# A change to a kernel

A Trainium2 kernel in raw Bass. Each change is traced through the code before it is run; then its result is given, and at the end why.

## The inputs

From the reference program:

~~~python
kernel_name = 'mk_macaron_d4_jaxref_r8_22bfd1'
~~~

The reference program's inputs, by name, type and shape:

~~~text
L0_attn_x: float32 [4, 1024, 128]
L0_attn_qkv_w: float32 [128, 384]
L0_attn_qkv_b: float32 [384]
L0_attn_out_w: float32 [128, 128]
L0_attn_out_b: float32 [128]
L0_attn_g_attn: float32 [128]
L0_attn_b_attn: float32 [128]
L0_attn_g1: float32 [128]
L0_attn_b1: float32 [128]
L0_attn_g2: float32 [128]
L0_attn_b2: float32 [128]
L0_attn_w_ctx: float32 [128, 128]
L0_attn_w_x: float32 [128, 128]
L0_attn_b_inl: float32 [128]
L0_attn_ff_w1: float32 [128, 512]
L0_attn_ff_b1: float32 [512]
L0_attn_ff_w2: float32 [512, 128]
L0_attn_ff_b2: float32 [128]
L0_ffn_w_gate: float32 [352, 128]
L0_ffn_w_up: float32 [352, 128]
L0_ffn_w_down: float32 [128, 352]
L1_attn_W_qkv: float32 [128, 384]
L1_attn_b_qkv: float32 [384]
L1_attn_W_out: float32 [128, 128]
L1_attn_b_out: float32 [128]
L1_ffn_gate_w: float32 [8, 128]
L1_ffn_gate_up_proj: float32 [8, 1024, 128]
L1_ffn_down_proj: float32 [8, 128, 512]
L2_attn_W_qkv: float32 [128, 384]
L2_attn_W_out: float32 [128, 128]
L2_ffn_shared_w1: float32 [512, 128]
L2_ffn_shared_w2: float32 [128, 512]
L2_ffn_experts_w1: float32 [8, 512, 128]
L2_ffn_experts_w2: float32 [8, 128, 512]
L2_ffn_gate_w: float32 [8, 128]
L3_attn_Wq: float32 [128, 128]
L3_attn_Wk: float32 [128, 128]
L3_attn_Wv: float32 [128, 128]
L3_attn_Wo: float32 [128, 128]
L3_ffn_w1_w: float32 [512, 128]
L3_ffn_w1_s: float32 [512]
L3_ffn_w2_w: float32 [512, 128]
L3_ffn_w2_s: float32 [512]
L3_ffn_h1_w: float32 [512, 512]
L3_ffn_h1_s: float32 [512]
L3_ffn_h2_w: float32 [512, 512]
L3_ffn_h2_s: float32 [512]
L3_ffn_w3_w: float32 [128, 512]
L3_ffn_w3_s: float32 [128]
~~~

## The kernel

This version passes the check below. Parts that the changes do not touch are left out, as marked.

~~~python
from contextlib import ExitStack, contextmanager
import numpy as np
import concourse.bass as bass
from concourse import mybir
F32 = mybir.dt.float32
BF16 = mybir.dt.bfloat16
U32 = mybir.dt.uint32
F32R = mybir.dt.float32r
ALU = mybir.AluOpType
ACT = mybir.ActivationFunctionType
AX = mybir.AxisListType
P = 128
# ... lines 13 to 15 left out
CW = CT * P
# ... lines 17 to 23 left out
    def sem(self, name):
        s = self.stack.enter_context(self.nc.semaphore(f"{self.name}_{name}"))
        self.sems.append(s)
        return s
    def sb(self, name, shape, dt=F32):
        return self.stack.enter_context(self.nc.sbuf_tensor(f"{self.name}_{name}", shape, dt))
# ... lines 30 to 45 left out
        self.eng, self.sem, self.at = eng, sem, 0
    def start(self, value):
        self.base, self.at = value, 0
# ... lines 49 to 66 left out
        mm = pe.matmul(out, lhs[i].bitcast(F32R), rhs[j].bitcast(F32R), start=start and k == 0, stop=stop and k == 2)
# ... lines 68 to 70 left out
class Front:
# ... lines 72 to 92 left out
    def power(self, p, c, u):
        p.wait_ge(self.s_mv, c + 1)
        p.tensor_tensor(self.ve[:, u, :], self.mv[:, u, :, 1], self.g.eps[:, 0:CT], ALU.add).then_inc(self.s_ve, 1)
        p.wait_ge(self.s_ve, c + 1)
        p.tensor_tensor(self.rstd[:, u, :], self.ve[:, u, :], self.g.mhalf[:, 0:CT], ALU.pow).then_inc(self.s_rstd, 1)
# ... lines 98 to 112 left out
    def copy(self, a, c, u, scale=1.0, bias=0.0):
        a.wait_ge(self.s_turned, c + 3)
        a.activation(self.xT[:, u, :], self.psT[:], ACT.Identity, bias=bias, scale=scale).then_inc(self.s_copied, 1)
    def ready(self, pe, c):
        pe.wait_ge(self.s_copied, c + 2)
def moe_stage(nc, g, name, w_up, w_down, gate_w, n_exp, gated, shared, loaded, prefetch=None):
    st = Stage(nc, name, prefetch)
    E, FT = 8, 4
# ... lines 121 to 146 left out
        st.sem(n) for n in ("logits", "up", "silu", "h_ready", "down", "summed", "gate_chain", "weights"))
    s_whi, s_wlo, s_xhi, s_xlo = (st.sem(n) for n in ("w_hi", "w_lo", "x_hi", "x_lo"))
    GATE_OPS, DIFF_OPS = 17, 13
    with st.block() as block:
# ... lines 151 to 161 left out
        def _(pe):
# ... lines 163 to 165 left out
            def body(c, u, last):
# ... lines 167 to 172 left out
                def down(i):
# ... lines 174 to 177 left out
                    for k in range(CT):
                        mm = pe.matmul(ps_d[(u * NE + e) % 2][:, k * P:(k + 1) * P], h[:, i % 2, k * P:(k + 1) * P],
                                       w_down[:, e, j, :], start=(j == 0 and k == 0), stop=(j == FT - 1 and k == CT - 1),
                                       skip_group_check=True)
                    mm.then_inc(s_down, 1)
                for i, (e, j) in enumerate(units):
# ... lines 184 to 188 left out
                    for bank, at in ((ps_g, 0), (ps_u, hid))[:2 if gated else 1]:
                        cut = slice(at + j * P, at + (j + 1) * P)
# ... lines 191 to 199 left out
        def _(a):
# ... lines 201 to 204 left out
            def body(c, u, last):
                for i in range(U):
# ... lines 207 to 213 left out
                    if i == 5:
                        a.wait_ge(s_gate, c * GATE_OPS + 1 + DIFF_OPS)
                        a.activation(w1[:], diff[:], ACT.Sigmoid)
                        a.activation(w2[:], diff[:], ACT.Sigmoid, scale=-1.0).then_inc(s_w, 1)
# ... lines 218 to 221 left out
        def _(v):
# ... lines 223 to 261 left out
            def add(c, u, e):
# ... lines 263 to 269 left out
            def body(c, u, last):
                choose(c)
                weighed = False
                for i, (e, j) in enumerate(units):
                    if gated:
                        v.wait_ge(s_silu, c * U + i + 1)
                        v.wait_ge(s_down, c * U + i + 1)
                        v.tensor_tensor(h[:, i % 2, :], s[:, i % 2, :], ps_u[i % 2][:], ALU.mult).then_inc(s_h, 1)
# ... lines 278 to 289 left out
def ffn3_stage(nc, g, name, w, loaded):
    st = Stage(nc, name)
    FT = 4
# ... lines 293 to 296 left out
    scale = w["f3_scale"]
# ... lines 298 to 313 left out
    with st.block() as block:
# ... lines 315 to 326 left out
        def _(pe):
            pe.sem_inc(f.s_turned, 2)
            pe.sem_inc(s_h[1], FT)
            def pair(c, u, j):
# ... lines 331 to 334 left out
                cut = slice(j * P, (j + 1) * P)
                x = (x_hi[:, u, :], x_lo[:, u, :])
                product(pe, pairs[0][:], [half[:, cut] for half in halves["f3_w1"]], x)
                product(pe, pairs[1][:], [half[:, cut] for half in halves["f3_w2"]], x).then_inc(s_up, 1)
# ... lines 339 to 347 left out
            def down(c):
                pe.wait_ge(s_summed, c + 1)
                for k in range(FT):
                    pe.wait_ge(s_h[2], c * FT + k + 1 + FT)
                    for t in range(CT):
                        mm = pe.matmul(ps_d[:, t * P:(t + 1) * P], h[2][:, k, t * P:(t + 1) * P], w3[:, k, :],
                                       start=(k == 0 and t == 0), stop=(k == FT - 1 and t == CT - 1),
                                       skip_group_check=True)
# ... lines 356 to 375 left out
        def _(a):
            a.sem_inc(f.s_copied, 1)
            a.sem_inc(s_h[2], FT)
            def silu(c, j):
                a.wait_ge(s_up, c * FT + j + 1)
                a.wait_ge(s_h[0], c * FT + j + 1)
                a.activation(s[:, j % 2, :], pairs[0][:], ACT.Silu, scale=scale[:, j:j + 1]).then_inc(s_silu, 1)
            def gelu(c, m, j):
                a.wait_ge(s_mid[m], c * FT + j + 1)
                a.activation(h[m + 1][:, j, :], banks[j][:], ACT.Gelu,
                             scale=scale[:, (m + 2) * FT + j:(m + 2) * FT + j + 1]).then_inc(s_h[m + 1], 1)
# ... lines 387 to 404 left out
        def _(v):
# ... lines 406 to 417 left out
            def hidden(c, j):
                v.wait_ge(s_silu, c * FT + j + 1)
                v.scalar_tensor_tensor(h[0][:, j, :], pairs[1][:], scale[:, FT + j:FT + j + 1], s[:, j % 2, :],
                                       ALU.mult, ALU.mult).then_inc(s_h[0], 1)
# ... lines 422 to 436 left out
            def body(c, u, last):
# ... lines 438 to 450 left out
                v.tensor_tensor(y[:], ps_d[:].rearrange("p (t n) -> p t n", n=P),
                                w["f3_s3"].unsqueeze(1).to_broadcast([P, CT, P]), ALU.mult).then_inc(s_y, 1)
                v.wait_ge(s_y, c + 1)
                xt = tile_of(g.x, c * CT, CT)
                v.scalar_tensor_tensor(xt, y[:], 0.5, xt, ALU.mult, ALU.add).then_inc(s_summed, 1)
# ... lines 456 to 460 left out
class Marks(Chain):
# ... lines 462 to 465 left out
    def round(self, b):
        self.start((b + 1) * self.per)
# ... lines 468 to 470 left out
    def wait(self, eng, b, name):
        eng.wait_ge(self.sem, (b + 1) * self.per + self.marks[name])
    def wait_before(self, eng, b, name):
        eng.wait_ge(self.sem, b * self.per + self.marks[name])
def linear_stage(nc, g, name, w, tables, q_scale, floor, loaded):
    st = Stage(nc, name)
# ... lines 477 to 485 left out
        st.ps(n) for n in ("ps_q", "ps_qs", "ps_k", "ps_ks", "ps_v", "ps_kv", "ps_out"))
    s_q, s_k, s_qe, s_ke, s_v, s_kv, s_num, s_out, s_vec, s_ones = (
        st.sem(n) for n in ("q_up", "k_up", "q_exp", "k_exp", "v_copied", "kv_added", "num", "out_up", "vec", "ones"))
# ... lines 489 to 492 left out
    with st.block() as block:
        @block.vector
        def _(v):
# ... lines 496 to 500 left out
            def body(b, last):
                m.round(b)
                for u in range(2):
# ... lines 504 to 513 left out
                    else:
                        m.mark(f"q{u}", v.tensor_scalar(q2[:, u, :], ps_q[:], 0.0, q_scale, ALU.max, ALU.mult))
                    v.wait_ge(s_k, c + 1)
                    if rope:
                        cos, sin = (tables[n][:, u * CT:(u + 1) * CT, :].unsqueeze(2).to_broadcast(wide) for n in ("cos", "sin"))
                        m.then(v.tensor_tensor(heads(k1[:, u, :]), heads(ps_k[:]), cos, ALU.mult))
                        m.then(v.tensor_tensor(heads(k2[:, u, :]), heads(ps_ks[:]), sin, ALU.mult))
                        m.mark(f"k{u}", v.tensor_tensor(k1[:, u, :], k1[:, u, :], k2[:, u, :], ALU.add))
# ... lines 522 to 527 left out
                    m.mark(f"qf{u}", v.scalar_tensor_tensor(qf[:, u, :], qe[:, u, :], 1.0, q2[:, u, :], ALU.min, ALU.add))
                    v.wait_ge(s_ke, c + 1)
                    v.wait_ge(s_kv, c + 1)
                    m.mark(f"kf{u}", v.scalar_tensor_tensor(kf[:, u, :], ke[:, u, :], 1.0, k2[:, u, :], ALU.min, ALU.add))
                v.wait_ge(s_kv, b * 2 + 4)
                m.then(v.tensor_tensor(kv[:], ps_kv[:, 0:P], g.blocks[:], ALU.mult))
                m.mark("cut", v.tensor_scalar(kz[:], g.blocks[:], ps_kv[:, P:P + 1], None, ALU.mult))
                for a in range(2):
# ... lines 536 to 538 left out
                    m.mark(f"o{a}", v.tensor_tensor(oT[:, a, :], ps_q[:], den[:, a, :], ALU.mult))
                for a in range(2):
                    v.wait_ge(s_out, b * 2 + a + 1)
                    xt = tile_of(g.x, (b * 2 + a) * CT, CT)
                    m.mark(f"x{a}", v.tensor_tensor(xt, ps_out[:].rearrange("p (t n) -> p t n", n=P), xt, ALU.add))
# ... lines 544 to 546 left out
        def _(p):
            f.power(p, 0, 0)
            def body(c, u, last):
                if not last:
                    f.power(p, c + 1, 1 - u)
            over_chunks(p, body)
        @block.tensor
        def _(pe):
# ... lines 555 to 559 left out
            def body(b, last):
                for u in range(2):
                    c = b * 2 + u
                    f.ready(pe, c)
                    m.wait(pe, b, "qf0") if u else m.wait_before(pe, b, "o1")
# ... lines 565 to 568 left out
                    m.wait(pe, b, "kf0") if u else m.wait_before(pe, b, "kf1")
                    pe.wait_ge(s_v, c + 1)
                    outs = [(ps_k, "k"), (ps_ks, "ks"), (ps_v, "v")] if rope else [(ps_k, "k"), (ps_v, "v")]
                    for bank, n in outs:
                        for t in range(CT):
                            mm = pe.matmul(bank[:, t * P:(t + 1) * P], f.xT[:, u, t * P:(t + 1) * P], w[n],
                                           start=(t == 0), stop=(t == CT - 1), skip_group_check=True)
# ... lines 576 to 578 left out
                    m.wait(pe, b, f"kf{u}")
# ... lines 580 to 584 left out
                m.wait(pe, b, "cut")
                for a in range(2):
                    if a:
                        m.wait(pe, b, "o0")
                    pe.matmul(ps_q[:], kv[:], qf[:, a, :], start=True, stop=True)
                    pe.matmul(ps_qs[:], kz[:], qf[:, a, :], start=True, stop=True).then_inc(s_num, 1)
                for a in range(2):
                    m.wait(pe, b, f"o{a}")
                    if a:
                        m.wait(pe, b, "x0")
                    for t in range(CT):
                        mm = pe.matmul(ps_out[:, t * P:(t + 1) * P], oT[:, a, t * P:(t + 1) * P], w["out"],
                                       start=(t == 0), stop=(t == CT - 1), skip_group_check=True)
# ... lines 598 to 600 left out
        def _(a):
# ... lines 602 to 605 left out
            def body(b, last):
                for u in range(2):
                    c = b * 2 + u
                    m.wait(a, b, f"q{u}")
                    a.activation(qe[:, u, :], (q1[:, u, :] if rope else ps_q[:]), ACT.Exp, scale=q_scale).then_inc(s_qe, 1)
                    a.wait_ge(s_k, c + 1)
                    a.wait_ge(s_kv, c + 2)
                    a.activation(v1[:, :, 0:P], ps_v[:].rearrange("p (t n) -> p t n", n=P), ACT.Copy).then_inc(s_v, 1)
                    m.wait(a, b, f"k{u}")
# ... lines 615 to 619 left out
BLOCK = 16
# ... lines 621 to 623 left out
class Fp4:
    VEC_OPS = 7
    def __init__(self, st, g, name, blocks):
        self.g, self.nb = g, blocks
        self.amax = st.sb(f"{name}_amax", [P, blocks])
        self.scale = st.sb(f"{name}_scale", [P, blocks])
# ... lines 630 to 636 left out
    def cut(self, ap, rows):
        return ap[0:rows].rearrange("p (b k) -> p b k", k=BLOCK)
    def scales(self, v, src, r, rows=P, nb=None):
        nb = nb or self.nb
        amax, scale, inv = (t[0:rows, 0:nb] for t in (self.amax, self.scale, self.inverse))
        self.mv.round(r)
        v.wait_ge(self.s_out, r + 1)
        self.mv.then(v.tensor_reduce(amax, src, AX.X, ALU.max, apply_absolute_value=True))
        self.mv.then(v.tensor_scalar(scale, amax, 1.0 / 6.0, 1e-12, ALU.mult, ALU.max))
        self.mv.mark("inverse", v.reciprocal(inv, scale))
    def divide(self, p, src, r, rows=P, nb=None):
        nb = nb or self.nb
        self.mv.wait(p, r, "inverse")
        p.wait_ge(self.s_out, r + 1)
        p.tensor_tensor(self.cut(self.v, rows)[:, 0:nb], src,
                        self.inverse[0:rows, 0:nb].unsqueeze(2).to_broadcast([rows, nb, BLOCK]), ALU.mult).then_inc(self.s_pool, 1)
    def round(self, v, r, rows=P, nb=None):
        nb = nb or self.nb
        a, b = self.v[0:rows, 0:nb * BLOCK], self.magic[0:rows, 0:nb * BLOCK]
        v.wait_ge(self.s_pool, r + 1)
        m = self.mv
        m.then(v.tensor_scalar(b.bitcast(U32), a.bitcast(U32), EXPONENT, None, ALU.bitwise_and))
        m.then(v.tensor_scalar(b, b, 1.0, FP4_MAGIC, ALU.max, ALU.mult))
        m.then(v.scalar_tensor_tensor(a, a, BELOW, b, ALU.mult, ALU.add))
        m.mark("rounded", v.tensor_tensor(a, a, b, ALU.subtract))
        assert m.at == self.VEC_OPS
    def back(self, p, dst, r, rows=P, nb=None):
        nb = nb or self.nb
        self.mv.wait(p, r, "rounded")
        q = self.cut(self.v, rows)[:, 0:nb]
        scale = self.scale[0:rows, 0:nb].unsqueeze(2).to_broadcast([rows, nb, BLOCK])
        if len(dst.shape) == 4:
            t = dst.shape[1]
            q = q.rearrange("p (t b) k -> p t b k", t=t)
            scale = self.scale[0:rows, 0:nb].rearrange("p (t b) -> p t b", t=t).unsqueeze(3).to_broadcast([rows, t, nb // t, BLOCK])
        p.tensor_tensor(dst, q, scale, ALU.mult).then_inc(self.s_out, 1)
# ... lines 673 to 675 left out
def ffn0_weights(nc, g, d, w_up, w_down):
    st = Stage(nc, "fp4w")
# ... lines 678 to 687 left out
    with st.block() as block:
# ... lines 689 to 693 left out
        def _(v):
            fp4.on(v)
            v.wait_ge(s_raw, 16 * len(jobs))
            for i, (_, rows, nb) in enumerate(jobs):
                fp4.scales(v, fp4.cut(raw[i], rows), i, rows, nb)
                fp4.round(v, i, rows, nb)
        @block.gpsimd
        def _(p):
            for i, (_, rows, nb) in enumerate(jobs):
                fp4.divide(p, fp4.cut(raw[i], rows), i, rows, nb)
                fp4.back(p, fp4.cut(q[i], rows), i, rows, nb)
        @block.tensor
        def _(pe):
            for i in range(6):
# ... lines 708 to 711 left out
                pe.transpose(bank[i % 2][:, 0:rows], q[i][0:rows, :], g.ident[0:rows, 0:rows]).then_inc(s_turned, 1)
            fp4.wait_done(pe, 6)
            for k, (at, rows) in enumerate(FFN0_CUTS):
                pe.wait_ge(s_copied, 5 + k)
                pe.transpose(bank[k % 2][0:rows, 0:P], q[6][:, at:at + rows], g.ident[:]).then_inc(s_turned, 1)
# ... lines 717 to 726 left out
def ffn0_stage(nc, g, name, w_up, w_down, prefetch=None):
    st = Stage(nc, name, prefetch)
    f = Front(st, g)
    fx = Fp4(st, g, "zq", CW // BLOCK)
# ... lines 731 to 735 left out
    hT = st.sb("hT", [P, 2, 3 * P])
# ... lines 737 to 741 left out
        st.sem(n) for n in ("up", "silu", "h", "h_turned", "h_copied", "down_tile", "down", "summed", "zeroed"))
# ... lines 743 to 746 left out
    with st.block() as block:
        @block.vector
        def _(v):
# ... lines 750 to 758 left out
            def hidden(c):
                for t in range(CT):
                    v.wait_ge(s_silu, c * CT + t + 1)
                    v.tensor_tensor(h[:, t, :], s[:, t % 2, :], ps_u[t % 2][:, 0:FFN0], ALU.mult).then_inc(s_h, 1)
# ... lines 763 to 768 left out
            fx.round(v, 0)
# ... lines 770 to 772 left out
            fx.round(v, 1)
            fh.round(v, 0)
            def body(c, u, last):
# ... lines 776 to 783 left out
                if left(c) >= 2:
                    fx.round(v, c + 2)
                if left(c) >= 1:
                    fh.round(v, c + 1)
                v.wait_ge(s_down, c + 1)
                xt = tile_of(g.x, c * CT, CT)
                v.scalar_tensor_tensor(xt, ps_d[:].rearrange("p (t n) -> p t n", n=P), 0.5, xt, ALU.mult, ALU.add).then_inc(s_sum, 1)
            over_chunks(v, body)
        @block.gpsimd
        def _(p):
# ... lines 794 to 796 left out
            f.power(p, 0, 0)
            fx.divide(p, blocks(f.xn[:, 0]), 0)
            f.power(p, 1, 1)
# ... lines 800 to 805 left out
            def body(c, u, last):
                if left(c) >= 2:
                    f.power(p, c + 2, u)
# ... lines 809 to 817 left out
        def _(pe):
# ... lines 819 to 833 left out
            def body(c, u, last):
# ... lines 835 to 837 left out
                def down(t):
# ... lines 839 to 841 left out
                    for k, (_, rows) in enumerate(FFN0_CUTS):
                        mm = pe.matmul(ps_d[:, t * P:(t + 1) * P], hT[0:rows, t % 2, k * P:(k + 1) * P], w_down[0:rows, k, :],
                                       start=(t == 0 and k == 0), stop=(t == CT - 1 and k == 2), skip_group_check=True)
                    mm.then_inc(s_down if t == CT - 1 else s_dt, 1)
                for t in range(CT):
                    pe.wait_ge(s_hc, c * CT + t + 1)
                    for k in range(3):
                        mm = pe.transpose(ps_h[:, k * P:(k + 1) * P], hq[:, t, k * P:(k + 1) * P], g.ident[:])
# ... lines 850 to 857 left out
        def _(a):
# ... lines 859 to 868 left out
            def body(c, u, last):
                if left(c) >= 1:
                    silu(c + 1)
                for t in range(CT):
                    a.wait_ge(s_ht, c * CT + t + 3)
                    a.copy(hT[:, t % 2, :], ps_h[:, 0:3 * P]).then_inc(s_hc, 1)
# ... lines 875 to 877 left out
class Steps:
    def __init__(self, sem, names):
        self.sem, self.names, self.per = sem, names, len(names)
    def start(self, eng):
        eng.sem_inc(self.sem, self.per)
    def round(self):
        self.k = 0
    def done(self, name, ins):
        assert self.names[self.k] == name, (self.names[self.k], name)
        self.k += 1
        ins.then_inc(self.sem, 1)
    def wait(self, eng, b, name):
        eng.wait_ge(self.sem, (b + 1) * self.per + self.names.index(name) + 1)
    def wait_before(self, eng, b, name):
        eng.wait_ge(self.sem, b * self.per + self.names.index(name) + 1)
class Norm:
# ... lines 894 to 910 left out
    def power(self, p, r):
        p.wait_ge(self.s_mv, r + 1)
        p.tensor_tensor(self.ve[:], self.mv[:, :, 1], self.g.eps[:, 0:CT], ALU.add).then_inc(self.s_ve, 1)
        p.wait_ge(self.s_ve, r + 1)
        p.tensor_tensor(self.rstd[:], self.ve[:], self.g.mhalf[:, 0:CT], ALU.pow).then_inc(self.s_rstd, 1)
    def apply(self, v, tiles, dst, r):
        v.wait_ge(self.s_rstd, r + 1)
        for k, t in enumerate(tiles):
            last = v.tensor_scalar(dst[k], t, self.mv[:, k, 0:1], self.rstd[:, k:k + 1], ALU.subtract, ALU.mult)
        return last
def qkv_stage(nc, g, name, w, affine, q_parts, k_parts, values, loaded):
    st = Stage(nc, name)
# ... lines 923 to 925 left out
    full = st.sb("full", [P, 2, CW])
    rest = st.sb("rest", [P, 2, 2, CW])
    parts = st.sb("parts", [P, 2, 2, 3, CW], BF16)
# ... lines 929 to 933 left out
    with st.block() as block:
        @block.sync
        def _(sp):
            for s in s_stored:
                sp.sem_inc(s, 32)
            def body(c, u, last):
                for side, dst in enumerate((q_parts, k_parts)):
                    sp.wait_ge(s_third[side], c + 1)
                    sp.wait_ge(s_second[side], c + 1)
                    sp.dma_start(dst[:, :, bass.ds(c * CW, CW)].rearrange("j p t -> p j t"), parts[:, u, side]).then_inc(s_stored[u], 16)
# ... lines 944 to 947 left out
        def _(p):
            def power(c, u):
                f.power(p, c, u)
                if affine:
                    again.power(p, c)
            power(0, 0)
            def body(c, u, last):
                if not last:
                    power(c + 1, 1 - u)
# ... lines 957 to 967 left out
        def _(v):
# ... lines 969 to 974 left out
            def body(c, u, last):
                if not last:
                    normed(v, c + 1, 1 - u)
                for side in range(2):
                    v.wait_ge(s_first[side], c + 2)
                    v.tensor_tensor(rest[:, u, side, :], full[:, side, :], parts[:, u, side, 0, :], ALU.subtract).then_inc(s_rest[side], 1)
                v.wait_ge(s_vup, c + 1)
                v.tensor_tensor(values[:, bass.ds(c * CT, CT), :, 0:HD], ps_v[:].rearrange("p (t h d) -> p t h d", t=CT, d=HD),
                                w["bv"].rearrange("p (h d) -> p h d", d=HD).unsqueeze(1).to_broadcast([P, CT, HEADS, HD]),
                                ALU.add).then_inc(s_vout, 1)
                for side in range(2):
                    v.wait_ge(s_second[side], c + 1)
                    v.tensor_tensor(parts[:, u, side, 2, :], rest[:, u, side, :], parts[:, u, side, 1, :], ALU.subtract).then_inc(s_third[side], 1)
            over_chunks(v, body)
        @block.tensor
        def _(pe):
# ... lines 991 to 994 left out
            def body(c, u, last):
# ... lines 996 to 1000 left out
                for t in range(CT):
                    mm = pe.matmul(ps_v[:, t * P:(t + 1) * P], f.xT[:, u, t * P:(t + 1) * P], w["v"],
                                   start=(t == 0), stop=(t == CT - 1), skip_group_check=True)
# ... lines 1004 to 1008 left out
        def _(a):
# ... lines 1010 to 1016 left out
            def body(c, u, last):
# ... lines 1018 to 1026 left out
                for side in range(2):
                    a.wait_ge(s_rest[side], c + 2)
                    a.activation(parts[:, u, side, 1, :], rest[:, u, side, :], ACT.Copy).then_inc(s_second[side], 1)
# ... lines 1030 to 1035 left out
def core_stage(nc, g, name, causal, q_parts, k_parts, m_dram, k_sb, values, att):
    st = Stage(nc, name)
# ... lines 1038 to 1040 left out
    pr = st.sb("pr", [P, 2, 2, 2, CW])
    vals = st.sb("vals", [P, 2, TPB, GH, 32])
    oT = st.sb("oT", [P, 2, CW])
# ... lines 1044 to 1049 left out
    two = [st.ps(f"two{i}", (P, 2, CW)) for i in range(2)]
    ps_o, ps_x = st.ps("ps_o"), st.ps("ps_x")
    tiles = []
    for h in range(GH):
        for qt in range(TPB):
            keys = (qt + 1) * P if causal else SEQ
            for kc in range(-(-keys // CW)):
                width = min(CW, keys - kc * CW)
                tiles.append((h, qt, kc, width, width - P if causal and (kc + 1) * CW >= keys else None))
    steps = []
    for c in range(2):
        for j in range((c + 1) * CT if causal else TPB):
            steps.append((c, j, max(0, j * P - c * CW) if causal else 0, causal and j >= c * CT))
# ... lines 1063 to 1115 left out
        st.sem(n) for n in ("first", "first_read", "row", "neg", "m_stored", "m_loaded", "second", "exp", "weighed", "moved",
                            "turned", "normed", "recip", "vals", "zero", "ones", "low"))
# ... lines 1118 to 1121 left out
    with st.block() as block:
# ... lines 1123 to 1167 left out
        def _(pe):
# ... lines 1169 to 1171 left out
            def emit(what, k, b, hq):
                n = b * GROUPS + hq
                if what == "first":
# ... lines 1175 to 1178 left out
                    mm = pe.matmul(one[k % 2][:, 0:width], q_sb[:, hq, h, qt * P:(qt + 1) * P],
                                   k_sb[:, hq, h, kc * CW:kc * CW + width], start=True, stop=mask is None)
# ... lines 1181 to 1183 left out
                elif what == "maxima":
                    pe.wait_ge(s_row, n + 1)
                    pe.wait_ge(s_read, n * (N1 + 2) + N1 + 1)
                    pe.matmul(one[0][0:GH * TPB, 0:P], mrow[:], g.ident[:], start=True, stop=True).then_inc(s_first, 2)
                elif what in ("second0", "second1"):
# ... lines 1189 to 1193 left out
                    for i in range(2):
                        h = hp * 2 + i
                        mm = pe.matmul(two[hp][:, i, off:CW], k_sb[:, hq, h, j * P:(j + 1) * P],
                                       q_sb[:, hq, h, c * CW + off:(c + 1) * CW], start=True, stop=not mask)
                        if mask:
                            mm = pe.matmul(two[hp][:, i, off:off + P], g.identb[:], g.mask_k, start=False, stop=True)
                    mm.then_inc(s_second, 1)
                elif what == "weigh":
# ... lines 1202 to 1207 left out
                    for h in range(GH):
                        mm = pe.matmul(ps_o[h * 32:(h + 1) * 32, off:CW], vals[:, hq % 2, j, h, :], pr[:, k % 2, h // 2, h % 2, off:CW],
                                       start=(j == 0), stop=(k in ends), skip_group_check=True)
                    mm.then_inc(s_weighed, 1)
                elif what == "out":
                    pe.wait_ge(s_moved, 2 * n + k + 2)
                    pe.wait_ge(s_normed, 2 * n + k + 1)
                    for t in range(CT):
                        mm = pe.transpose(ps_x[:, t * P:(t + 1) * P], oT[:, k, t * P:(t + 1) * P], g.ident[:])
# ... lines 1217 to 1219 left out
        def _(a):
            a.sem_inc(s_exp, 2)
            a.sem_inc(s_moved, 1)
            def emit(what, k, b, hq):
                n = b * GROUPS + hq
                if what in ("second0", "second1"):
# ... lines 1226 to 1228 left out
                    a.activation(pr[:, k % 2, hp, :, off:CW], two[hp][:, :, off:CW], ACT.Exp, scale=HD ** -0.5).then_inc(s_exp, 1)
                elif what == "move":
# ... lines 1231 to 1235 left out
        def _(v):
# ... lines 1237 to 1241 left out
            def emit(what, k, b, hq):
# ... lines 1243 to 1248 left out
                elif what == "rows":
                    v.wait_ge(s_read, base + N1 + 2)
                    v.tensor_reduce(mrow[:], mx[:], AX.X, ALU.max).then_inc(s_row, 1)
                elif what == "maxima":
# ... lines 1253 to 1255 left out
                    v.tensor_scalar(nm[:, 0, :], turned, -1.0, None, ALU.mult).then_inc(s_neg, 1)
                    v.wait_ge(s_neg, n * 3 + 1)
                    v.scalar_tensor_tensor(left[:], turned, -1.0, nm[:, 0, :], ALU.mult, ALU.subtract).then_inc(s_read, 2)
# ... lines 1259 to 1261 left out
                    v.tensor_tensor(nm[:, 2, :], left[:], nm[:, 1, :], ALU.subtract).then_inc(s_neg, 1)
                elif what == "out":
# ... lines 1264 to 1267 left out
                    v.tensor_tensor(att[:, bass.ds(b * TPB + k * CT, CT), hq * GH * HD:(hq + 1) * GH * HD].rearrange("p t (h d) -> p t h d", d=HD),
                                    heads[:, :, :, 0:HD], rec[:].unsqueeze(3).to_broadcast([P, CT, GH, HD]), ALU.mult).then_inc(s_normed, 1)
            over_groups(v, emit)
def project_stage(nc, g, name, att, w_out, b_out, prefetch=None):
    st = Stage(nc, name, prefetch)
    taken = st.sb("taken", [P, 2, CT, P])
    aT = st.sb("aT", [P, 2, CW])
# ... lines 1275 to 1278 left out
    with st.block() as block:
# ... lines 1280 to 1286 left out
        def _(pe):
            pe.sem_inc(s_turned, 2)
            def turn(c, u):
                pe.wait_ge(s_taken, c + 1)
                pe.wait_ge(s_copied, c + 1)
                for t in range(CT):
                    mm = pe.transpose(ps_t[u][:, t * P:(t + 1) * P], taken[:, u, t, :], g.ident[:])
                mm.then_inc(s_turned, 1)
            turn(0, 0)
            def body(c, u, last):
                if not last:
                    turn(c + 1, 1 - u)
                pe.wait_ge(s_copied, c + 3)
                pe.wait_ge(s_summed, c + 1)
                for t in range(CT):
                    mm = pe.matmul(ps_o[u][:, t * P:(t + 1) * P], aT[:, u, t * P:(t + 1) * P], w_out,
                                   start=(t == 0), stop=(t == CT - 1), skip_group_check=True)
                mm.then_inc(s_up, 1)
            over_chunks(pe, body)
        @block.scalar
        def _(a):
            a.sem_inc(s_copied, 2)
            a.sem_inc(s_up, 2)
            def body(c, u, last):
                a.wait_ge(s_turned, c + 3)
                a.wait_ge(s_up, c + 1)
                a.copy(aT[:, u, :], ps_t[u][:]).then_inc(s_copied, 1)
            over_chunks(a, body)
        @block.vector
        def _(v):
            v.sem_inc(s_summed, 2)
            def body(c, u, last):
                v.wait_ge(s_up, c + 3)
                v.tensor_tensor(y[:, u], ps_o[u][:].rearrange("p (t n) -> p t n", n=P), b_out.unsqueeze(1).to_broadcast([P, CT, P]),
                                ALU.add).then_inc(s_y, 1)
                v.wait_ge(s_y, c + 1)
                xt = tile_of(g.x, c * CT, CT)
                v.tensor_tensor(xt, y[:, u], xt, ALU.add).then_inc(s_summed, 1)
            over_chunks(v, body)
def finish0_stage(nc, g, name, att, w):
    ITERS, DT, FT = 8, 0.1, 4
    st = Stage(nc, name)
    n0, n1, n2 = (Norm(st, g, n) for n in ("norm0", "norm1", "norm2"))
    A, B, C, D = ([st.ps(f"{n}{a}") for a in range(2)] for n in "ABCD")
# ... lines 1331 to 1337 stand in the diff
    ff = [(a, j) for a in two for j in range(FT)]
# ... lines 1339 to 1345 stand in the diff
        vec_names += [f"z{a}"]
# ... lines 1347 to 1358 stand in the diff
        return ap.rearrange("p (t n) -> p t n", n=P)
# ... lines 1360 to 1377 stand in the diff
                    pe.wait_ge(s_taken, b * 2 + a + 1)
                    vec_s.wait_before(pe, b, f"z3{a}")
                    for t in range(CT):
                        mm = pe.transpose(A[a][:, t * P:(t + 1) * P], taken[:, a, t, :], g.ident[:])
                    pe_s.done(f"turn_att{a}", mm)
                for a in two:
                    act_s.wait(pe, b, f"aT{a}")
                    vec_s.wait_before(pe, b, f"y{a}")
                    for t in range(CT):
                        pe.matmul(B[a][:, t * P:(t + 1) * P], aT[:, a, t * P:(t + 1) * P], w["out"], start=(t == 0), stop=(t == CT - 1),
                                  skip_group_check=True)
                    pe_s.done(f"c{a}", pe.matmul(C[a][:], w["out"], aT[:, a, :], start=True, stop=True))
                for a in two:
                    vec_s.wait(pe, b, f"zn{a}")
                    for t in range(CT):
                        mm = pe.transpose(A[a][:, t * P:(t + 1) * P], zn[:, a, t, :], g.ident[:])
                    pe_s.done(f"turn_z{a}", mm)
                for i, a in scan:
                    if i == 0:
                        vec_s.wait(pe, b, f"z2a{a}")
                        act_s.wait(pe, b, f"s{a}")
# ... lines 1399 to 1412 stand in the diff
                    for t in range(CT):
                        mm = pe.transpose(C[a][:, t * P:(t + 1) * P], zn[:, a, t, :], g.ident[:])
                    pe_s.done(f"turn_h{a}", mm)
                def f2(a, j):
                    act_s.wait(pe, b, f"gelu{a}{j}")
                    for t in range(CT):
                        mm = pe.matmul(B[a][:, t * P:(t + 1) * P], h4[:, a, j, t * P:(t + 1) * P], w["ff2"][:, j, :],
                                       start=(j == 0 and t == 0), stop=(j == FT - 1 and t == CT - 1), skip_group_check=True)
                    pe_s.done(f"f2_{a}{j}", mm)
                for k, (a, j) in enumerate(ff):
                    act_s.wait(pe, b, f"hT{a}")
                    if k >= 2:
                        act_s.wait(pe, b, "gelu%d%d" % ff[k - 2])
                    pe_s.done(f"f1_{a}{j}", pe.matmul(D[k % 2][:], w["ff1"][:, j * P:(j + 1) * P], hT[:, a, :], start=True, stop=True))
                    if j:
                        f2(a, j - 1)
                    if j == FT - 1:
                        f2(a, j)
            over_batches(pe, body)
        @block.scalar
        def _(s):
            act_s.start(s)
            def body(b, last):
                act_s.round()
                for a in two:
                    pe_s.wait(s, b, f"turn_att{a}")
                    act_s.done(f"aT{a}", s.activation(aT[:, a, :], A[a][:], ACT.Copy))
                for a in two:
                    pe_s.wait(s, b, f"c{a}")
                    act_s.done(f"cT{a}", s.activation(cT[:, a, :], C[a][:], ACT.Identity, bias=w["b_out_col"]))
# ... lines 1443 to 1452 stand in the diff
                    act_s.done(f"hT{a}", s.activation(hT[:, a, :], C[a][:], ACT.Identity, bias=w["b2"], scale=w["g2"]))
                for k, (a, j) in enumerate(ff):
                    pe_s.wait(s, b, f"f1_{a}{j}")
                    act_s.done(f"gelu{a}{j}", s.activation(h4[:, a, j, :], D[k % 2][:], ACT.Gelu, bias=w["ff_b1"][:, j:j + 1]))
            over_batches(s, body)
# ... lines 1458 to 1463 stand in the diff
            def body(b, last):
                vec_s.round()
                xt = [[flat(tile_of(g.x, (b * 2 + a) * CT + k)) for k in range(CT)] for a in two]
                for a in two:
                    n0.statistics(v, xt[a], b * 2 + a)
                    own(b, f"z{a}", n0.apply(v, xt[a], tiles(z, a), b * 2 + a))
                for a in two:
                    pe_s.wait(v, b, f"c{a}")
                    own(b, f"z2a{a}", v.tensor_tensor(z[:, a], cut(B[a][:]), z[:, a], ALU.add))
                    own(b, f"z2b{a}", v.tensor_tensor(z[:, a], z[:, a], w["b_out"].unsqueeze(1).to_broadcast([P, CT, P]), ALU.add))
                    n1.statistics(v, tiles(z, a), b * 2 + a)
                    vec_s.done(f"zn{a}", n1.apply(v, tiles(z, a), tiles(zn, a), b * 2 + a))
# ... lines 1476 to 1490 stand in the diff
                for a in two:
                    pe_s.wait(v, b, f"f2_{a}{FT - 1}")
                    own(b, f"y{a}", v.tensor_tensor(z[:, a], cut(B[a][:]), z[:, a], ALU.add))
                    xc = tile_of(g.x, (b * 2 + a) * CT, CT)
                    own(b, f"x{a}", v.tensor_tensor(xc, z[:, a], xc, ALU.add))
            over_batches(v, body)
class Globals:
    pass
def build(nc, d, out, parts=None):
    g = Globals()
    with ExitStack() as stack:
        def sb(name, shape, dt=F32):
            return stack.enter_context(nc.sbuf_tensor(name, shape, dt))
        def sem(name):
            return stack.enter_context(nc.semaphore(name))
        g.x = sb("x", [P, TILES, P])
        g.ident = sb("ident", [P, P])
        g.mhalf = sb("minus_half", [P, 8])
        g.eps = sb("eps", [P, 8])
        g.blocks = sb("blocks", [P, P])
        g.identb = sb("ident_bf16", [P, P], BF16)
        g.mask_f = sb("mask_f32", [P, 2, P])
        g.mask = sb("mask", [P, 2, P], BF16)
        g.mask_q, g.mask_k = g.mask[:, 0, :], g.mask[:, 1, :]
        g.falling = sb("falling", [P, CT * 8])
        g.ar1 = sb("arena1", [P, 12800])
        until_layer3 = stack.enter_context(ExitStack())
        g.ar2 = until_layer3.enter_context(nc.sbuf_tensor("arena2", [P, 9224], F32))
        loaded = {}
        def loads(sp, layer, pairs):
            s = loaded[layer][0]
            for dst, src in pairs:
                sp.dma_start(dst, src).then_inc(s, 16)
            loaded[layer][1] += 16 * len(pairs)
        for layer in ("a0", "l1", "l2", "a2", "l3"):
            loaded[layer] = [sem(f"loaded_{layer}"), 0]
        s_first = sem("loaded_first")
        w1_up = g.ar1[:, 0:8192].rearrange("p (e n) -> p e n", e=8)
        w1_down = g.ar1[:, 8192:12288].rearrange("p (e j n) -> p e j n", e=8, j=4)
        w1_gate = g.ar1[:, 12288:12296]
        pairs1 = [(g.ar1[:, 0:8192], d["m1_up"]), (g.ar1[:, 8192:12288], d["m1_down"]), (w1_gate, d["m1_gate"])]
        w2_up = g.ar2[:, 0:4608].rearrange("p (e n) -> p e n", e=9)
# ... lines 1533 to 1568 left out
        cut0 = {n: a0[:, k * P:(k + 1) * P] for k, n in enumerate(("q", "k", "v", "out", "ctx", "x"))}
# ... lines 1570 to 1578 left out
        st = Stage(nc, "start")
        s_set = st.sem("set")
        with st.block() as block:
            @block.sync
            def _(sp):
                sp.dma_start(g.ident[:], d["ident"]).then_inc(s_first, 16)
# ... lines 1585 to 1590 left out
            def _(v):
# ... lines 1592 to 1594 left out
                v.tensor_copy(g.identb[:], g.ident[:]).then_inc(s_set, 1)
# ... lines 1596 to 1606 left out
        for part in todo:
# ... lines 1608 to 1632 left out
            if part == 10:
                linear_stage(nc, g, "attn3", w_a3, None, 1.0, (ALU.add, 1e-6), [loaded["l3"]])
# ... lines 1635 to 1638 left out
        st = Stage(nc, "end")
# ... lines 1640 to 1645 left out
def layout(i):
    c = np.ascontiguousarray
    d = {"x": i["L0_attn_x"]}
    d["ident"] = np.eye(P, dtype=np.float32)
# ... lines 1650 to 1680 left out
    a = {n: i[f"L0_attn_{n}"] for n in ("qkv_w", "qkv_b", "out_w", "out_b", "g_attn", "b_attn", "g1", "b1", "g2", "b2", "w_ctx", "w_x",
                                        "b_inl", "ff_w1", "ff_b1", "ff_w2", "ff_b2")}
    bq, bk, bv = np.split(a["qkv_b"], 3)
    d["a0"] = np.concatenate([a["qkv_w"], a["out_w"], a["w_ctx"], a["w_x"], a["ff_w1"], tiled(a["ff_w2"])], axis=1)
# ... lines 1685 to 1703 left out
~~~

## The check

Each version is built for the chip and then run in the instruction-level simulator with its race detector on. The run must end, and the outputs must be finite and agree with the reference within bounds. A version can fail by a data race, a semaphore race, a deadlock, NaN or inf, wrong values, a read of memory that it has not written, or a refusal by the build. The simulator fills memory that was never written with NaN and refuses most reads of bytes that still belong to an earlier tile.

## Change 1, to the kernel above

~~~diff
--- before.py
+++ after.py
@@ -1331,7 +1331,10 @@
     taken = st.sb("taken", [P, 2, CT, P])
     s_taken = st.sem("taken")
     z, zn = st.sb("z", [P, 2, CT, P]), st.sb("zn", [P, 2, CT, P])
-    aT, cT, sT, vT, uT, hT = (st.sb(n, [P, 2, CW]) for n in ("aT", "cT", "sT", "vT", "uT", "hT"))
+    aT, cT, sT, tT, wT, uT, hT = (st.sb(n, [P, 2, CW]) for n in ("aT", "cT", "sT", "tT", "wT", "uT", "hT"))
+    vT = st.sb("vT", [P, 2, 2, CW])
+    w_x = st.sb("w_x", [P, P])
+    s_wx = st.sem("w_x")
     h4 = st.sb("h4", [P, 2, FT, CW])
     two = range(2)
     scan = [(i, a) for i in range(ITERS) for a in two]
@@ -1339,7 +1342,7 @@
     pe_s = Steps(st.sem("tensor"), [f"turn_att{a}" for a in two] + [f"c{a}" for a in two] + [f"turn_z{a}" for a in two]
                  + [f"u{i}{a}" for i, a in scan] + [f"turn_s{a}" for a in two] + [f"turn_h{a}" for a in two]
                  + [n for a, j in ff for n in ([f"f1_{a}{j}"] + ([f"f2_{a}{j - 1}"] if j else []) + ([f"f2_{a}{j}"] if j == FT - 1 else []))])
-    act_s = Steps(st.sem("scalar"), [f"aT{a}" for a in two] + [f"cT{a}" for a in two] + [f"s{a}" for a in two]
+    act_s = Steps(st.sem("scalar"), [f"aT{a}" for a in two] + [f"cT{a}" for a in two] + [n + str(a) for a in two for n in "st"]
                   + [f"u{i}{a}" for i, a in scan] + [f"hT{a}" for a in two] + [f"gelu{a}{j}" for a, j in ff])
     vec_names = []
     for a in two:
@@ -1347,12 +1350,13 @@
     for a in two:
         vec_names += [f"z2a{a}", f"z2b{a}", f"zn{a}"]
     for i, a in scan:
-        vec_names += [f"d{i}{a}"] + ([f"v{i}{a}"] if i else []) + [f"s{i}{a}"]
+        vec_names += [f"v{i}{a}"] + ([f"w{i}{a}"] if i < ITERS - 1 else [])
     for a in two:
         vec_names += [f"z3{a}", f"hn{a}", f"b{a}"]
     for a in two:
         vec_names += [f"y{a}", f"x{a}"]
     vec_s = Steps(st.sem("vector"), vec_names)
+    pool_s = Steps(st.sem("gpsimd"), [f"t{i}{a}" for i, a in scan])
     def tiles(t, a):
         return [t[:, a, k, :] for k in range(CT)]
     def cut(ap):
@@ -1360,18 +1364,29 @@
     with st.block() as block:
         @block.gpsimd
         def _(p):
+            pool_s.start(p)
             def body(b, last):
-                pe_s.round()
+                pool_s.round()
                 for a in two:
                     pe_s.wait_before(p, b, f"turn_att{a}")
                     p.tensor_copy(taken[:, a], tile_of(att, (b * 2 + a) * CT, CT)).then_inc(s_taken, 1)
-                for n in (n0, n1, n2):
+                for n in (n0, n1):
                     for a in two:
                         n.power(p, b * 2 + a)
+                for i, a in scan:
+                    if i == 0:
+                        act_s.wait(p, b, f"t{a}")
+                    elif i == ITERS - 1:
+                        pool_s.wait(p, b, f"t{i - 1}{a}")
+                    vec_s.wait(p, b, f"w{i}{a}" if i < ITERS - 1 else f"v{i}{a}")
+                    pool_s.done(f"t{i}{a}", p.tensor_tensor(tT[:, a, :], tT[:, a, :], vT[:, a, i % 2, :], ALU.add))
+                for a in two:
+                    n2.power(p, b * 2 + a)
             over_batches(p, body)
         @block.tensor
         def _(pe):
             pe_s.start(pe)
+            pe.wait_ge(s_wx, 1)
             def body(b, last):
                 pe_s.round()
                 for a in two:
@@ -1399,14 +1414,17 @@
                         act_s.wait(pe, b, f"cT{a}")
                     else:
                         act_s.wait(pe, b, f"u{i - 1}{a}")
-                    pe.matmul(B[a][:], w["ctx"], cT[:, a, :], start=True, stop=False)
-                    if i:
-                        vec_s.wait(pe, b, f"s{i - 1}{a}")
-                    pe_s.done(f"u{i}{a}", pe.matmul(B[a][:], w["x"], sT[:, a, :], start=False, stop=True))
+                    if i == 0:
+                        pe.matmul(B[a][:], w["ctx"], cT[:, a, :], start=True, stop=False, skip_group_check=True)
+                        mm = pe.matmul(B[a][:], w["x"], sT[:, a, :], start=False, stop=False, skip_group_check=True)
+                    else:
+                        vec_s.wait(pe, b, f"v{i - 1}{a}")
+                        mm = pe.matmul(B[a][:], w_x[:], vT[:, a, (i - 1) % 2, :], start=False, stop=i == ITERS - 1, skip_group_check=True)
+                    pe_s.done(f"u{i}{a}", mm)
                 for a in two:
-                    vec_s.wait(pe, b, f"s{ITERS - 1}{a}")
+                    pool_s.wait(pe, b, f"t{ITERS - 1}{a}")
                     for t in range(CT):
-                        mm = pe.transpose(A[a][:, t * P:(t + 1) * P], sT[:, a, t * P:(t + 1) * P], g.ident[:])
+                        mm = pe.transpose(A[a][:, t * P:(t + 1) * P], tT[:, a, t * P:(t + 1) * P], g.ident[:])
                     pe_s.done(f"turn_s{a}", mm)
                 for a in two:
                     vec_s.wait(pe, b, f"hn{a}")
@@ -1443,10 +1461,12 @@
                 for a in two:
                     pe_s.wait(s, b, f"turn_z{a}")
                     act_s.done(f"s{a}", s.activation(sT[:, a, :], A[a][:], ACT.Identity, bias=w["b1"], scale=w["g1"]))
+                    act_s.wait(s, b, f"s{a}")
+                    act_s.done(f"t{a}", s.activation(tT[:, a, :], sT[:, a, :], ACT.Copy, scale=100.0))
                 for i, a in scan:
                     pe_s.wait(s, b, f"u{i}{a}")
                     if i:
-                        vec_s.wait(s, b, f"d{i - 1}{a}")
+                        vec_s.wait(s, b, f"v{i - 1}{a}")
                     act_s.done(f"u{i}{a}", s.activation(uT[:, a, :], B[a][:], ACT.Tanh, bias=w["b_inl"]))
                 for a in two:
                     pe_s.wait(s, b, f"turn_h{a}")
@@ -1458,6 +1478,7 @@
         @block.vector
         def _(v):
             vec_s.start(v)
+            v.tensor_scalar(w_x[:], w["x"], DT * DT, None, ALU.mult).then_inc(s_wx, 1)
             def own(b, name, ins):
                 vec_s.done(name, ins)
                 vec_s.wait(v, b, name)
@@ -1476,15 +1497,17 @@
                 for i, a in scan:
                     act_s.wait(v, b, f"u{i}{a}")
                     if i == 0:
-                        own(b, f"d{i}{a}", v.tensor_tensor(vT[:, a, :], uT[:, a, :], sT[:, a, :], ALU.subtract))
+                        own(b, f"v{i}{a}", v.scalar_tensor_tensor(vT[:, a, 0, :], sT[:, a, :], -1.0, uT[:, a, :], ALU.mult, ALU.add))
                     else:
-                        own(b, f"d{i}{a}", v.tensor_tensor(hT[:, a, :], uT[:, a, :], sT[:, a, :], ALU.subtract))
-                        own(b, f"v{i}{a}", v.scalar_tensor_tensor(vT[:, a, :], vT[:, a, :], 1.0 - DT, hT[:, a, :], ALU.mult, ALU.add))
-                    vec_s.done(f"s{i}{a}", v.scalar_tensor_tensor(sT[:, a, :], vT[:, a, :], DT * DT, sT[:, a, :], ALU.mult, ALU.add))
-                    vec_s.wait(v, b, f"s{i}{a}")
+                        vec_s.wait(v, b, f"w{i - 1}{a}")
+                        own(b, f"v{i}{a}", v.scalar_tensor_tensor(vT[:, a, i % 2, :], wT[:, a, :], DT * DT, uT[:, a, :], ALU.mult, ALU.add))
+                    if i < ITERS - 1:
+                        pool_s.wait(v, b, f"t{i - 1}{a}") if i else act_s.wait(v, b, f"t{a}")
+                        vec_s.done(f"w{i}{a}", v.scalar_tensor_tensor(wT[:, a, :], vT[:, a, i % 2, :], 100.0 * (1.0 - DT) - 1.0, tT[:, a, :],
+                                                                      ALU.mult, ALU.subtract))
                 for a in two:
                     pe_s.wait(v, b, f"turn_s{a}")
-                    own(b, f"z3{a}", v.tensor_tensor(z[:, a], cut(A[a][:]), z[:, a], ALU.add))
+                    own(b, f"z3{a}", v.scalar_tensor_tensor(z[:, a], cut(A[a][:]), DT * DT, z[:, a], ALU.mult, ALU.add))
                     n2.statistics(v, tiles(z, a), b * 2 + a)
                     own(b, f"hn{a}", n2.apply(v, tiles(z, a), tiles(zn, a), b * 2 + a))
                     own(b, f"b{a}", v.tensor_tensor(z[:, a], z[:, a], w["ff_b2"].unsqueeze(1).to_broadcast([P, CT, P]), ALU.add))
~~~

### Trace

1. The hunks, in diff order.
   - Buffers: `tT`, `wT` added; `vT` becomes `[P, 2, 2, CW]`; `w_x` `[P, P]` and semaphore `s_wx` added.
   - Names: `act_s` gains `t{a}`; `vec_names` swaps d/v/s for v and w; `pool_s` is new.
   - GpSimd: adds `tT += vT` over the scan, moves `n2.power` after it, replaces `pe_s.round()`.
   - TensorE: `B[a]` becomes one accumulation across eight trips; `turn_s` transposes `tT`.
   - ScalarE: `tT = 100 sT`; its tanh waits on `v{i-1}`.
   - VectorE: builds `w_x`, rewrites the recurrence, scales `A[a]` in `z3`.

2. Is the algebra the same? Old: v_i = 0.9 v_{i-1} + u_i - s_i, s_{i+1} = s_i + 0.01 v_i. New: t_0 = 100 s_0, t_{i+1} = t_i + v_i, so s_i = 0.01 t_i. `wT` holds (100·0.9 - 1) v_i - t_i = 89 v_i - t_i. Times 0.01 this is 0.9 v_i - 0.01 (t_i + v_i) = 0.9 v_i - s_{i+1}. Adding u_{i+1} gives v_{i+1}. Trip 0 gives u_0 - s_0. The final t_8 enters `z3` times 0.01, which is s_8. The values agree up to fp32 rounding.

3. Does the PSUM sum match? Trip 0: ctx with `start=True`, then x·s_0. Trip i adds `w_x` times v_{i-1}, with `w_x` = 0.01 x, so the bank holds ctx·c + x·s_i. The Trainium skill's PSUM page says a matmul without the first flag adds where the bit is set, and trip 0 set the bits in all columns. Only `B[a]` is touched; other starts between hit the other `B` bank, which has its own zero region. ScalarE reads mid-group; the same page allows a synchronised read there, and every matmul of the group carries `skip_group_check=True`.

4. Is `B[a]` ordered? At trip 0 `vec_s.wait(pe, b, f"z2a{a}")` closes VectorE's read. Trip i keeps `act_s.wait(pe, b, f"u{i - 1}{a}")` before adding. ScalarE waits for `u{i}{a}` before reading. After trip 7, `f2` waits on gelu, which follows u7 on ScalarE. No bank overlap.

5. Name lists. `act_s`: `[n + str(a) for a in two for n in "st"]` gives s0, t0, s1, t1; the code emits s0, t0, s1, t1. `vec_names` gives v00, w00, v01, w01, ..., v60, w60, v61, w61, v70, v71; the code calls `own` v, then w only for i < 7. `pool_s` gives t00, t01, ..., t71, as emitted. The assertions hold. With `per` 16, `start` adds 16, and t00 of batch 0 waits for 17, the first increment. The dropped `pe_s.round()` was redundant, since TensorE's body calls it.

6. `vT` slots. v0 goes to slot 0, v1 to slot 1, v2 to slot 0. May v2 overwrite v0 early? Readers of v0: TensorE u1, GpSimd t0, VectorE w0. v2 waits for ScalarE u2, which waited for TensorE u2, after u1 in program order. GpSimd t0: VectorE waits `t0` before w1, ahead of v2. w0 is waited before v1. In the middle, v5 replaces v3: t3 was waited before w4. Last, v7 replaces v5: t5 was waited before w6. Next batch, v0 and v1 reuse slots whose last readers include t6 and t7; VectorE passed `turn_s{a}`, which waited for t7. TensorE u7 precedes `turn_s`. Closed.

7. `tT`. w_i must read t_i before GpSimd adds v_i: `vec_s.wait(p, b, f"w{i}{a}" ...)` holds t_i for i < 7. VectorE waits for `t{i-1}` before w_i, so it sees the previous sum. At i = 7 no w7 exists; v7 implies w6 was complete. Does GpSimd order its own read of the previous sum? For 1..6, w_i itself follows t{i-1}; at 7 the explicit `pool_s.wait(p, b, f"t{i - 1}{a}")` does it. The next batch's ScalarE rewrite waits for `turn_z{a}`, which TensorE issues after `turn_s{a}` read `tT` and after `zn{a}` from VectorE.

8. `wT`: v_i waits for w{i-1}, then reads; `own` waits v_i before w_i overwrites. `uT`: ScalarE waits for v{i-1}, its only reader; across batches u0 follows `z2a` of the new batch, issued after v7's wait. `sT`: readers are u0, v0 and the ScalarE scaling, which waits on `s{a}`; v0 reaches it behind act u0. The next write follows the new `zn{a}`. `hT` loses its VectorE user, which removes accesses only.

9. `w_x`: written once from `w["x"]` by VectorE, waited by TensorE with `pe.wait_ge(s_wx, 1)` before any use. Who guarantees `w["x"]` is loaded? It lies in `a0` beside `w["q"]`, and the `qkv_stage` call has a `loaded` argument; its exact wait is left out. The old stage read it without a load wait of its own as well, through TensorE; the new read is only earlier in the same stage. The stage boundary itself is among the omitted lines.

10. Could the new order hang? GpSimd does n0 and n1 powers, then t00, which needs act t0 and w00. w00 needs v00 and act t0; v00 needs act u00, which needs TensorE u00, which needs s0, cT0 and z2a0. None needs GpSimd t. Middle: t30 needs w30, which needs t20. Last: `turn_s0` needs t70, which needs v70. Then VectorE's n2 statistics for a = 0 follow `turn_s0`; the n2 power is reached after t71, whose v71 VectorE has already issued. No cycle.

11. Operands. GpSimd adds SBUF only. `z3` has one PSUM input and one SBUF input. All VectorE inputs start at partition 0. ScalarE Copy with immediate scale 100 fits func(scale·in + bias). `turn_s` writes `A[a]` after ScalarE's read was waited through `s{a}`.

12. Space: with CW 512, growth is one 4096-byte buffer, `vT` by 4096, and 512 for `w_x`: seven `[P,2,CW]` plus 8192 is 36864 against 24576, so the growth is 12288 + 512 = 12800 bytes, which corrects the first count. `TILES` and the allocations of `att` are left out, so no total can be formed.

13. Weighing: the riskiest new access is GpSimd's in-place add on `tT` beside VectorE's w read; the pair `w{i}` and `t{i-1}` closes it. Residual doubts are the unseen space total and reading an open group. The printed lines forecast a pass.

Verdict before the run: it passes the check (chance of passing: 86 in 100).

### Result

The version passed the check.

## Why change 1 passed

A near version failed with a data race:

~~~text
RaceCondition: Single-core race (core 0)
READ(finish0_tT) without proper synchronization with prior op WRITE(finish0_tT) which is Pool instruction #140, but this READ is only synchronized with Pool instructions through #139.
Prior Instruction I-8594 :  PL TensorTensor wait:S[finish0_vector]>=R[Pool_tmp_8591] out=[dt.float32@finish0_tT_set:[[1024, 128], [1, 512]]] in=[dt.float32@finish0_tT_set:[[1024, 128], [1, 512]], dt.float32@finish0_vT_set:[[2048, 128], [1, 512]]] op=AluOpType.add  update:S[finish0_gpsimd]++1
[cut]
~~~

From that version to this one:

~~~diff
--- before.py
+++ after.py
@@ -1377,4 +1377,6 @@
                     if i == 0:
                         act_s.wait(p, b, f"t{a}")
+                    elif i == ITERS - 1:
+                        pool_s.wait(p, b, f"t{i - 1}{a}")
                     vec_s.wait(p, b, f"w{i}{a}" if i < ITERS - 1 else f"v{i}{a}")
                     pool_s.done(f"t{i}{a}", p.tensor_tensor(tT[:, a, :], tT[:, a, :], vT[:, a, i % 2, :], ALU.add))
@@ -1497,10 +1499,9 @@
                     if i == 0:
                         own(b, f"v{i}{a}", v.scalar_tensor_tensor(vT[:, a, 0, :], sT[:, a, :], -1.0, uT[:, a, :], ALU.mult, ALU.add))
-                        act_s.wait(v, b, f"t{a}")
                     else:
                         vec_s.wait(v, b, f"w{i - 1}{a}")
                         own(b, f"v{i}{a}", v.scalar_tensor_tensor(vT[:, a, i % 2, :], wT[:, a, :], DT * DT, uT[:, a, :], ALU.mult, ALU.add))
-                        pool_s.wait(v, b, f"t{i - 1}{a}")
                     if i < ITERS - 1:
+                        pool_s.wait(v, b, f"t{i - 1}{a}") if i else act_s.wait(v, b, f"t{a}")
                         vec_s.done(f"w{i}{a}", v.scalar_tensor_tensor(wT[:, a, :], vT[:, a, i % 2, :], 100.0 * (1.0 - DT) - 1.0, tT[:, a, :],
                                                                       ALU.mult, ALU.subtract))
~~~

The risky access is GpSimd's in-place `tT` add. Each `t{i}` reads what `t{i-1}` wrote, and both run on GpSimd. The rule comes from the message: such a read must be synchronised with the earlier Pool write, and issue order on the queue did not count.

For trips 1 to 6 the order passes through VectorE. `pool_s.wait(v, b, f"t{i - 1}{a}")` precedes `w{i}{a}`, and GpSimd waits for that w. Trip 7 has no w. GpSimd waits for `v7{a}`, and VectorE's last Pool wait before `v70` is the one for `t51`, ahead of `w61`. The line that covers `t6{a}` is `pool_s.wait(p, b, f"t{i - 1}{a}")` under `elif i == ITERS - 1`.

The near version lacks that line. VectorE did wait for `t6{a}` there, but only after `own` had signalled `v7{a}`, so the wait gave GpSimd nothing. `t51` and `t60` are neighbours on GpSimd, which fits "only synchronized with Pool instructions through #139" and a prior write #140. The reader's text is cut; it is likely `t70` reading the output of `t60`. The moved VectorE waits order trips 0 to 6 as before and drop only the useless wait of trip 7.

The trace in hindsight. Step 7 decided it: it asked whether GpSimd orders its own read of the previous sum, and closed trips 1 to 6 through w and trip 7 through the explicit Pool wait.

Step 12 is false at first: "growth is one 4096-byte buffer". `tT` and `wT` are two such buffers, 8192 bytes. With 4096 more for `vT` and 512 for `w_x` the growth is 12800, which the step itself reached.

Step 9 rested on left-out load waits and the stage boundary, and step 12 on an unprinted total. The pass settles both for the build and simulator, as it does step 13's doubt about reading an open group. None of this was run on a chip.

To carry over. When an accumulation moves to GpSimd in place, check for every trip, the last above all, that a completion wait covers the previous Pool write before the next read. A wait on another engine counts only if it comes before the signal that GpSimd waits for.
